# A change to a kernel

A Trainium2 kernel in raw Bass. Each change is traced through the code before it is run; then its result is given, and at the end why.

## The inputs

From the reference program:

~~~python
kernel_name = 'mk_lm_tower_d4_tok_ids768_r4_a88902'
~~~

The reference program's inputs, by name, type and shape:

~~~text
x: int32 [16, 128]
L0_tok_token_emb_table: float32 [119547, 192]
L0_tok_token_type_emb_table: float32 [2, 192]
L0_tok_full_position_emb_table: float32 [128, 192]
L0_attn_Wq: float32 [192, 192]
L0_attn_bq: float32 [192]
L0_attn_Wk: float32 [192, 192]
L0_attn_bk: float32 [192]
L0_attn_Wv: float32 [192, 192]
L0_attn_bv: float32 [192]
L0_ffn_router_w: float32 [16, 192]
L0_ffn_w1: float32 [192, 3072]
L0_ffn_w2: float32 [3072, 192]
L1_attn_norm_w: float32 [192]
L1_attn_norm_b: float32 [192]
L1_attn_in_w: float32 [768, 192]
L1_attn_conv_w: float32 [384, 4]
L1_attn_conv_b: float32 [384]
L1_attn_xproj_w: float32 [44, 384]
L1_attn_dt_w: float32 [384, 12]
L1_attn_dt_b: float32 [384]
L1_attn_A_log: float32 [384, 16]
L1_attn_D: float32 [384]
L1_attn_out_w: float32 [192, 384]
L1_ffn_Wr: float32 [8, 192]
L1_ffn_W1: float32 [8, 768, 192]
L1_ffn_b1: float32 [8, 768]
L1_ffn_W2: float32 [8, 192, 768]
L1_ffn_b2: float32 [8, 192]
L1_ffn_sW1: float32 [768, 192]
L1_ffn_sb1: float32 [768]
L1_ffn_sW2: float32 [192, 768]
L1_ffn_sb2: float32 [192]
L2_attn_w_qkv: float32 [576, 192]
L2_attn_b_qkv: float32 [576]
L2_attn_w_proj: float32 [192, 192]
L2_attn_b_proj: float32 [192]
L2_ffn_P: float32 [8, 192, 16]
L2_ffn_C: float32 [8, 64, 16]
L2_ffn_W1: float32 [8, 64, 16, 32]
L2_ffn_b1: float32 [8, 64, 32]
L2_ffn_W2: float32 [8, 64, 32, 16]
L2_ffn_b2: float32 [8, 64, 16]
L2_ffn_G1: float32 [128, 64]
L2_ffn_g1b: float32 [64]
L2_ffn_G2: float32 [64, 192]
L2_ffn_g2b: float32 [192]
L3_attn_w_qkv: float32 [192, 2304]
L3_attn_scale: float32 [12]
L3_attn_w_out: float32 [768, 192]
L3_attn_b_out: float32 [192]
L3_ffn_switch_w: float32 [192, 8]
L3_ffn_switch_b: float32 [8]
L3_ffn_w1: float32 [8, 192, 768]
L3_ffn_b1: float32 [8, 768]
L3_ffn_w2: float32 [8, 768, 192]
L3_ffn_b2: float32 [8, 192]
~~~

## The kernel

This version passes the check below. Parts that the changes do not touch are left out, as marked.

~~~python
from contextlib import ExitStack
import concourse.bass as bass
from concourse import mybir
F32 = mybir.dt.float32
BF16 = mybir.dt.bfloat16
I32 = mybir.dt.int32
U32 = mybir.dt.uint32
U8 = mybir.dt.uint8
I16 = mybir.dt.int16
BF16_ONE = 0x3F80
ALU = mybir.AluOpType
ACT = mybir.ActivationFunctionType
AX = mybir.AxisListType
P = 128
NB = 16
D = 192
DC = 96
NG = 4
GS = NB // NG
GT = GS * P
# ... lines 21 to 25 left out
class Chain:
    def __init__(self, eng, sem):
        self.eng, self.sem, self.base, self.n = eng, sem, 0, 0
    def round(self, i, per_round, before=0):
        assert self.n == before
        self.base, self.n = before + i * per_round, 0
        self.per_round = per_round
    def end_round(self, before=0):
        assert self.n == self.per_round, self.n
        self.n = before
    def after(self, rounds):
        self.base, self.n = rounds * self.per_round, 0
    def step(self, ins):
        self.n += 1
        ins.then_inc(self.sem, 1)
        self.eng.wait_ge(self.sem, self.base + self.n)
# ... lines 42 to 52 left out
    def sb(self, name, shape, dt=F32):
        return self.ctx.enter_context(self.nc.sbuf_tensor(f"{self.name}_{name}", shape, dt))
# ... lines 55 to 63 left out
def embed_stage(nc, m, a):
    with Stage(nc, "emb") as s:
# ... lines 66 to 72 left out
        base, second = s.sb("base", [P, NB, D]), s.sb("second", [P, NB, D])
# ... lines 74 to 77 left out
        q_turned = s.sb("q_turned", [DC, 2, NW], BF16)
        q_row = s.sb("q_row", [P, NW])
# ... lines 80 to 90 left out
        def _(sp):
# ... lines 92 to 100 left out
            sp.dma_start(m.q_turned, q_turned[:]).then_inc(q_out, 16)
            sp.dma_start(m.q_row, q_row[:]).then_inc(q_out, 16)
# ... lines 103 to 127 left out
        def _(act):
# ... lines 129 to 134 left out
            for c in range(2):
                last = nc.scalar.activation(q_turned[:, c, :], q_ps[c][0:DC, :], ACT.Copy)
            last.then_inc(q_kept, 1)
            act.wait_ge(q_rows, 1)
            nc.scalar.activation(q_row[:].rearrange("p (n t) -> p n t", n=2), row_ps[:, :, 0:4 * DC], ACT.Copy)\
# ... lines 140 to 145 left out
        def _(v):
# ... lines 147 to 164 left out
            for b in range(NB):
                last = nc.vector.scalar_tensor_tensor(base[:, b, :], types[:, 0, :], seg_is[:, 0, b:b + 1], pos[:],
                                                      ALU.mult, ALU.add)
            c.step(last)
            v.wait_ge(second_ready, 1)
            c.step(nc.vector.tensor_tensor(base[:], base[:], second[:], ALU.add))
# ... lines 171 to 177 stand in the diff
    c.step(nc.vector.tensor_tensor(work, work, var, ALU.mult))
    c.step(nc.vector.tensor_scalar(work, work, -0.5, 0.5, ALU.mult, ALU.add))
    c.step(nc.vector.tensor_tensor(work, work, rstd, ALU.mult))
    c.step(nc.vector.tensor_tensor(rstd, rstd, work, ALU.add))
def exp_steps(nc, c, x, n, p, bits):
    c.step(nc.vector.tensor_scalar(x, x, -87.0, None, ALU.max))
    c.step(nc.vector.tensor_scalar(n, x, 1.44269504, RND, ALU.mult, ALU.add))
    c.step(nc.vector.tensor_scalar(n, n, -RND, None, ALU.add))
    c.step(nc.vector.scalar_tensor_tensor(x, n, -LN2_HI, x, ALU.mult, ALU.add))
    c.step(nc.vector.scalar_tensor_tensor(x, n, -LN2_LO, x, ALU.mult, ALU.add))
    c.step(nc.vector.tensor_scalar(p, x, 1.0 / 5040, None, ALU.mult))
    for inverse in (720, 120, 24, 6, 2, 1):
        c.step(nc.vector.scalar_tensor_tensor(p, p, 1.0 / inverse, x, ALU.add, ALU.mult))
# ... lines 191 to 201 stand in the diff
        rstd = s.sb("rstd", [P, NB])
        turned = [s.psum(f"turned{i}", [P, 2, 512]) for i in range(RING)]
        route_ps = [s.psum(f"route_ps{i}", [P, 512]) for i in range(2)]
        if router is not None:
            wr = s.sb("wr", [DC if wide is None else P, 2, n_routes])
# ... lines 207 to 213 left out
        if gate is not None:
            gate.tiles(s, HB)
        block = s.block()
        def half(k):
            return slice(k * HB, (k + 1) * HB)
        @block.sync
        def _(sp):
            if router is not None:
                sp.dma_start(wr[:], a[router]).then_inc(w_in, 16)
# ... lines 223 to 227 left out
            for dst, array, done in ahead:
                sp.dma_start(dst, a[array] if isinstance(array, str) else array).then_inc(done, 16)
        @block.vector
        def _(v):
            c = Chain(v, dve)
            def spread(k):
# ... lines 234 to 242 stand in the diff
                c.step(nc.vector.tensor_tensor(var[:, at], stats[:, at, 2], stats[:, at, 5], ALU.add))
                c.step(nc.vector.tensor_tensor(apart[:, at], apart[:, at], apart[:, at], ALU.mult))
                c.step(nc.vector.tensor_scalar(var[:, at], var[:, at], 1.0 / D, LN_EPS, ALU.mult, ALU.add))
                c.step(nc.vector.scalar_tensor_tensor(var[:, at], apart[:, at], 0.25, var[:, at], ALU.mult, ALU.add))
                v.sem_inc(var_ready, 1)
# ... lines 248 to 256 left out
            def rows(g):
                at = slice(g * GS, (g + 1) * GS)
                for t in range(g * GS, g * GS + GS // 2):
                    last = nc.vector.tensor_scalar(m.xn[:, t, :], src[:, t, :], rstd[:, t:t + 1], shifted[:, t:t + 1],
# ... lines 261 to 282 left out
            if tail is not None:
                tail(v)
        @block.tensor
        def _(pe):
            def turn(g):
# ... lines 288 to 291 left out
                for t in range(g * GS, (g + 1) * GS):
                    at, x = slice(t % GS * P, (t % GS + 1) * P), m.xn[:, t, :]
                    bank = turned[g % RING]
                    if wide is None:
# ... lines 296 to 301 left out
            def routes(g):
# ... lines 303 to 305 left out
                for t in range(g * GS, (g + 1) * GS):
                    for c in range(2):
                        at = (t % GS) * n_routes
                        rows_c = DC if wide is None else (P, D - P)[c]
                        last = nc.tensor.matmul(route_ps[g % 2][:, at:at + n_routes],
                                                (m.xt if wide is None else wide)[0:rows_c, c, t * P:(t + 1) * P],
                                                wr[0:rows_c, c, :], start=(c == 0), stop=(c == 1))
                last.then_inc(routed, 1)
            if router is not None:
                pe.wait_ge(w_in, 16)
            for g in range(NG):
                turn(g)
                if router is not None and g:
                    routes(g - 1)
            if router is not None:
                routes(NG - 1)
        @block.scalar
        def _(act):
            def keep_logits(g):
                act.wait_ge(routed, g + 1)
                nc.scalar.activation(m.logits[:, g * GS:(g + 1) * GS, 0:n_routes],
                                     route_ps[g % 2][:, 0:GS * n_routes].rearrange("p (t e) -> p t e", e=n_routes),
# ... lines 328 to 331 left out
            def keep_cols(g):
                act.wait_ge(turned_ready, g + 1)
                if wide is None:
                    nc.scalar.activation(m.xt[:, :, g * GT:(g + 1) * GT], turned[g % RING][0:DC], ACT.Copy)\
                        .then_inc(cols_ready, 1)
                else:
                    cols = slice(g * GT, (g + 1) * GT)
                    nc.scalar.activation(wide[:, 0, cols], turned[g % RING][:, 0], ACT.Copy)
                    for row in (0, D - P):
                        last = nc.scalar.activation(wide[row:row + D - P, 1, cols], turned[g % RING][0:D - P, 1],
                                                    ACT.Copy)
                    last.then_inc(cols_ready, 1)
            def rows(g):
                act.wait_ge(scaled, g * GS // HB + 1)
                for t in range(g * GS + GS // 2, (g + 1) * GS):
                    last = nc.scalar.activation(m.xn[:, t, :], src[:, t, :], ACT.Identity, bias=shifted[:, t:t + 1],
# ... lines 348 to 352 left out
            for g in range(NG):
# ... lines 354 to 357 left out
                    for j in range(NG // 2, NG):
                        rows(j)
                if router is not None and g:
                    keep_logits(g - 1)
            if router is not None:
                keep_logits(NG - 1)
# ... lines 364 to 370 stand in the diff
        gain = s.sb("gain", [P, D])
        shift = s.sb("shift", [P, D])
        turned = [s.psum(f"turned{i}", [P, 2, 512]) for i in range(RING)]
        names = "w_in dve var_ready std_ready scaled second_ready std2_ready y_rows act_rows rows_ready turned_ready cols_ready"
        (w_in, dve, var_ready, std_ready, scaled, second_ready, std2_ready, y_rows, act_rows, rows_ready, turned_ready,
         cols_ready) = (s.sem(n) for n in names.split())
        block = s.block()
        def half(k):
            return slice(k * HB, (k + 1) * HB)
# ... lines 380 to 382 left out
        def _(sp):
            sp.dma_start(gain[:], a[affine[0]]).then_inc(w_in, 16)
            sp.dma_start(shift[:], a[affine[1]]).then_inc(w_in, 16)
            for dst, array, done in ahead:
# ... lines 387 to 389 left out
            for g in range(NG):
                pool.wait_ge(y_rows, g + 1)
                pool.wait_ge(act_rows, g + 1)
                nc.gpsimd.tensor_tensor(m.h[:, group(g)], m.h[:, group(g)], y[:, group(g)], ALU.add)
        @block.vector
        def _(v):
# ... lines 396 to 404 stand in the diff
                c.step(nc.vector.tensor_tensor(plain[:, at], stats[:, at, 2], stats[:, at, 5], ALU.add))
                c.step(nc.vector.tensor_tensor(apart[:, at], apart[:, at], apart[:, at], ALU.mult))
                c.step(nc.vector.tensor_scalar(plain[:, at], plain[:, at], 1.0 / D, None, ALU.mult))
                c.step(nc.vector.scalar_tensor_tensor(plain[:, at], apart[:, at], 0.25, plain[:, at], ALU.mult, ALU.add))
                c.step(nc.vector.tensor_scalar(var[:, at], plain[:, at], LN_EPS, None, ALU.add))
                v.sem_inc(var_ready, 1)
# ... lines 411 to 462 left out
        def _(act):
            def rows(g):
                act.wait_ge(scaled, g * GS // HB + 1)
# ... lines 466 to 482 left out
class Gate:
    def __init__(self, E, top, soft_first, bias=None, keep_probs=False, keep_rank=False):
        self.E, self.top, self.soft_first, self.bias = E, top, soft_first, bias
        self.keep_probs, self.keep_rank = keep_probs, keep_rank
    def tiles(self, s, n):
        E = self.E
        self.n = n
        self.top_v = s.sb("top_v", [P, n])
        self.e, self.rank, self.whole, self.part = (s.sb(x, [P, n, E]) for x in ("e", "rank", "whole", "part"))
        self.bits = s.sb("bits", [P, n, E], I32)
        self.work = s.sb("work", [P, n, E, E])
        self.bias_sb = s.sb("bias", [P, E])
    def rank_steps(self, nc, c, vals):
        E = self.E
        for e in range(E):
# ... lines 498 to 500 left out
            if e + 1 < E:
                last = nc.vector.tensor_tensor(self.work[:, :, e, e + 1:E], vals[:, :, e + 1:E],
                                               vals[:, :, e:e + 1].to_broadcast([P, self.n, E - 1 - e]), ALU.is_gt)
        c.step(last)
        c.step(nc.vector.tensor_reduce(self.rank[:], self.work[:], AX.X, ALU.add))
    def steps(self, nc, c, m, at):
        E, full = self.E, [P, self.n, self.E]
        lg, share, top_v, e, rank = m.logits[:, at, 0:E], m.gate[:, at, 0:E], self.top_v, self.e, self.rank
# ... lines 509 to 524 left out
        if self.keep_probs:
            c.step(nc.vector.tensor_reduce(m.prob_max[:, at], e[:], AX.X, ALU.max))
            c.step(nc.vector.tensor_copy(m.chosen[:, at], rank[:]))
        else:
            c.step(nc.vector.tensor_reduce(top_v[:], share, AX.X, ALU.add))
            c.step(nc.vector.reciprocal(top_v[:], top_v[:]))
# ... lines 531 to 536 stand in the diff
    first = [sum(tiles[:e]) for e in range(E)]
    owner = [e for e in range(E) for _ in range(tiles[e])]
    REST = D - P
    with Stage(nc, name) as s:
        ht = [s.sb(f"ht{i}", [P, GT]) for i in range(NHT)]
        up = [s.psum(f"up{i}", [P, 512]) for i in range(NUP)]
# ... lines 543 to 545 left out
        dn_ready, dn_added = s.sem("dn_ready"), s.sem("dn_added")
        dve = s.sem("dve")
        gate.tiles(s, HB)
# ... lines 549 to 555 left out
        def _(pe):
            def up_products(g, p):
                cols = slice(g * GT, (g + 1) * GT)
                for f in (2 * p, 2 * p + 1):
# ... lines 560 to 562 left out
                    nc.tensor.matmul(up[k % NUP][:], w1_sb[:, 0, f, :], wide[:, 0, cols], start=True, stop=False)
                for f in (2 * p, 2 * p + 1):
                    rows = slice(REST * (f % 2), REST * (f % 2 + 1))
                    nc.tensor.matmul(up[(g * NT + f) % NUP][:], w1_sb[rows, 1, f, :], wide[rows, 1, cols],
                                     start=False, stop=True).then_inc(up_ready, 1)
            def down_products(g, e):
                x = g * E + e
                pe.wait_ge(h_ready, g * NT + first[e] + tiles[e])
                if x >= 2:
                    pe.wait_ge(dn_added, x - 1)
# ... lines 573 to 588 left out
        def _(act):
            for g in range(NG):
                for f in range(NT):
                    k = g * NT + f
                    act.wait_ge(up_ready, k + 1)
                    if k >= NHT:
                        old = k - NHT
                        act.wait_ge(dn_ready, old // NT * E + owner[old % NT] + 1)
                    nc.scalar.activation(ht[k % NHT][:], up[k % NUP][:], func).then_inc(h_ready, 1)
        @block.vector
        def _(v):
            c = Chain(v, dve)
            c.step(nc.vector.memset(gate.work[:], 0.0))
            for k in range(2):
                gate.steps(nc, c, m, slice(k * HB, (k + 1) * HB))
            for g in range(NG):
                for e in range(E):
                    x = g * E + e
                    v.wait_ge(dn_ready, x + 1)
                    v.wait_ge(dn_added, x)
                    for t in range(g * GS, (g + 1) * GS):
# ... lines 610 to 615 stand in the diff
W1_COLS, W2_COLS = 2 * F3 * P, (F3 + 1) * D
XRING, ORING = 6, 4
EARLY = 2
XW = D + 1
def grouped_stage(nc, m, a, w):
    with Stage(nc, "gr") as s:
# ... lines 622 to 631 left out
        ahead = s.sb("ahead", [P, E3, NB], BF16)
        total = s.sb("total", [P, E3], BF16)
        n_tiles, ends, starts = (s.sb(n, [P, E3]) for n in ("n_tiles", "ends", "starts"))
# ... lines 635 to 653 left out
        (placed, tiles_known, counted, split, cleared, scattered, turned, kept_x,
         homed, w1_ready, w2_ready, up_ready, h_ready, dn_ready, o_ready, s_up, s_h, s_dn, s_added, dve) = (s.sem(n) for n in (
             "placed tiles_known counted split cleared scattered turned kept_x "
             "homed w1_ready w2_ready up_ready h_ready dn_ready o_ready s_up s_h s_dn s_added dve").split())
        rows_in = [s.sem(f"rows_in{i}") for i in range(XRING)]
        stored = [s.sem(f"stored{i}") for i in range(ORING)]
        back = [s.sem(f"back{b}") for b in range(NB)]
# ... lines 661 to 664 left out
        def _(sp):
# ... lines 666 to 674 left out
            for b in range(NB):
                sp.dma_start(brought[:, b], o_rows[b]).then_inc(back[b], 16)
# ... lines 677 to 716 left out
        def _(pe):
# ... lines 718 to 726 left out
            def shared_down(g):
                pe.wait_ge(s_h, F3 * (g + 1))
                for t in range(GS):
                    j = g * GS + t
                    if j >= 2:
                        pe.wait_ge(s_added, j - 1)
# ... lines 733 to 766 left out
            flat = [x[:].rearrange("p e t -> p (e t)") for x in (picked_bf, ahead)]
# ... lines 768 to 771 left out
            for g in range(EARLY):
# ... lines 773 to 775 left out
            shared_down(EARLY - 1)
            pe.wait_ge(s_added, GS * EARLY)
# ... lines 778 to 787 left out
            for g in range(EARLY, NG):
                shared_up(g)
                if g > EARLY:
# ... lines 791 to 793 left out
        def _(act):
# ... lines 795 to 803 left out
            for g in range(EARLY):
# ... lines 805 to 812 left out
            for g in range(EARLY, NG):
                keep_shared(g)
        @block.vector
        def _(v):
# ... lines 817 to 828 left out
            c.step(nc.vector.tensor_tensor(ahead[:], upto[:], picked[:], ALU.subtract))
# ... lines 830 to 835 left out
            c.step(nc.vector.tensor_tensor_scan(ends[:], m.ones[:, 0:E3], n_tiles[:], 0.0, ALU.mult, ALU.add))
            c.step(nc.vector.tensor_tensor(starts[:], ends[:], n_tiles[:], ALU.subtract))
# ... lines 838 to 847 left out
            c.step(nc.vector.tensor_tensor(past[:], along(tiles[:], 2, ids), along(ends[0:1, :], 1, ids), ALU.is_ge))
# ... lines 849 to 856 left out
            def add_shared(g):
                for t in range(GS):
                    j = g * GS + t
                    v.wait_ge(s_dn, j + 1)
                    nc.vector.scalar_tensor_tensor(m.h[:, j, :], dn[j % 2][:, 0:D], 0.2, m.h[:, j, :],
                                                   ALU.mult, ALU.add).then_inc(s_added, 1)
# ... lines 863 to 875 left out
            for g in range(EARLY):
# ... lines 877 to 880 left out
                    keep_x(i + 1)
                if i:
                    keep_o(i - 1)
            keep_o(NT3 - 1)
            for b in range(NB):
                v.wait_ge(back[b], 16)
# ... lines 887 to 894 stand in the diff
KEY_OF = (0, 0, 1)
RET_GROUPS = (4, 4, 4, 2, 2)
def retention_stage(nc, m, w, scratch):
    ends = [sum(RET_GROUPS[:i + 1]) - 1 for i in range(len(RET_GROUPS))]
    with Stage(nc, "ret") as s:
        wq, wk, wkv, bq, bk, bkv, decay, mean_w, w_in = (w.wq, w.wk, w.wkv, w.bq, w.bk, w.bkv, w.decay, w.mean_w,
# ... lines 901 to 909 left out
        back = s.sb("back", [P, NB, D])
# ... lines 911 to 920 left out
        def batches(i):
            return slice(ends[i] + 1 - RET_GROUPS[i], ends[i] + 1)
        @block.sync
        def _(sp):
            for i in range(len(ends)):
                sp.wait_ge(normed, i + 1)
                for b in range(NB)[batches(i)]:
                    sp.dma_start(scratch[b:b + 1].rearrange("b h s d -> s (b h) d"), o[:, b]).then_inc(stored, 16)
                sp.wait_ge(stored, 16 * (ends[i] + 1))
                sp.dma_start(back[:, batches(i), :], scratch[batches(i)].rearrange("b h s d -> b (h s d)")
                             .rearrange("b (s e) -> s b e", e=D)).then_inc(back_in, 16)
        @block.tensor
        def _(pe):
# ... lines 934 to 970 left out
            def turn(b):
                pe.wait_ge(ot_kept, b + 1)
                pe.wait_ge(o_added, b)
                pe.wait_ge(mean_kept, sum(e <= b - 1 for e in ends))
                pe.wait_ge(eps_added, sum(e <= b - 2 for e in ends))
# ... lines 976 to 983 left out
            def variances(i):
                n = RET_GROUPS[i] * H0
                pe.wait_ge(rsq_ready, i + 1)
                pe.wait_ge(o_added, min(ends[i] + 2, NB))
# ... lines 988 to 992 left out
            for b in range(NB):
                scores(b)
                if b - 1 in ends:
                    means(ends.index(b - 1))
                if b - 2 in ends:
                    variances(ends.index(b - 2))
# ... lines 999 to 1004 left out
            means(len(ends) - 1)
            variances(len(ends) - 1)
        @block.scalar
        def _(act):
# ... lines 1009 to 1027 left out
            for b in range(NB):
                if b - 2 in ends:
                    roots(ends.index(b - 2))
# ... lines 1031 to 1033 left out
            roots(len(ends) - 1)
        @block.vector
        def _(v):
# ... lines 1037 to 1056 left out
            def sums(i):
                n = RET_GROUPS[i]
                v.wait_ge(o_added, ends[i] + 1)
                nc.vector.tensor_reduce(rs[:, 0:n], o[:, batches(i)], AX.X, ALU.add).then_inc(rs_ready, 1)
            def centre(i):
                n = RET_GROUPS[i]
                heads = [P, n, H0, HD0]
                x, part = o[:, batches(i)], sq[:, 0:n]
# ... lines 1065 to 1071 left out
            def scaled(i):
                n = RET_GROUPS[i]
                heads = [P, n, H0, HD0]
                x = o[:, batches(i)]
                spread = o_ps[:, 432:432 + n * H0].rearrange("p (b h) -> p b h", h=H0)
                v.wait_ge(var_ready, i + 1)
                nc.vector.tensor_scalar(var[:, 0:n], spread, LN_EPS, None, ALU.add).then_inc(eps_added, 1)
                v.wait_ge(std_ready, i + 1)
                c.step(nc.vector.reciprocal(inv[:, 0:n], std[:, 0:n]))
                newton_steps(nc, c, inv[:, 0:n], var[:, 0:n], std[:, 0:n])
                nc.vector.tensor_tensor(x, x, along(inv[:, 0:n], 3, heads), ALU.mult).then_inc(normed, 1)
            def add_back(i):
                v.wait_ge(back_in, 16 * (i + 1))
                nc.vector.tensor_tensor(m.h[:, batches(i), :], m.h[:, batches(i), :], back[:, batches(i), :], ALU.add)
            for x in kv:
                last = nc.vector.memset(x[:, 2 * D:], 0.0)
            last.then_inc(padded, 1)
            v.wait_ge(w_in, 128)
            biased(0)
            for b in range(NB):
                decayed(b)
                if b - 1 in ends:
                    centre(ends.index(b - 1))
                if b - 2 in ends:
                    scaled(ends.index(b - 2))
                if b - 4 in ends:
                    add_back(ends.index(b - 4))
                if b + 1 < NB:
                    biased(b + 1)
                gather(b)
                if b in ends:
                    sums(ends.index(b))
# ... lines 1104 to 1112 stand in the diff
E7, F7 = 8, 6
N_ABOVE = 3
def switch_stage(nc, m, a):
    with Stage(nc, "sw") as s:
        w1 = s.sb("w1", [P, 2, E7 * F7, P])
        w2 = s.sb("w2", [P, E7 * F7, D])
        b1 = s.sb("b1", [P, E7 * F7])
        b2 = s.sb("b2", [P, E7, D])
        base = s.sb("base", [P, E7])
# ... lines 1122 to 1126 left out
        wide = s.sb("wide", [P, NB * D])
        above = [wide[:].bitcast(BF16)[:, i * T:(i + 1) * T] for i in range(N_ABOVE)]
# ... lines 1129 to 1140 left out
        y = wide[:].rearrange("p (t d) -> p t d", d=D)
# ... lines 1142 to 1145 left out
        HB = NB // 2
# ... lines 1147 to 1159 left out
        def _(sp):
# ... lines 1161 to 1163 left out
            sp.dma_start(base[:], a["slot_base"]).then_inc(consts_in, 16)
# ... lines 1165 to 1186 left out
        def _(pool):
            nc.gpsimd.memset(zero[:], 0.0).then_inc(zeroed, 1)
            for b in range(NB):
                pool.wait_ge(placed, b // HB + 1)
# ... lines 1191 to 1200 left out
        def _(pe):
            nc.tensor.transpose(col_ps[0:NB, 0:P], m.prob_max[:], m.ident[:]).then_inc(turned, 1)
            pe.wait_ge(zeroed, 1)
            for k in range(2):
                nc.tensor.matmul(cnt_ps[k][:, 0:HB * E7], m.ones[0:SLOT_P, :], zero[:, 0:HB * E7], start=True,
                                 stop=False)
            for i in range(2 * NB):
                k, j = divmod(i, NB)
                pe.wait_ge(compared, i + 1)
                for t in range(HB):
                    at = (k * HB + t) * P
                    last = nc.tensor.matmul(cnt_ps[k][:, t * E7:(t + 1) * E7], above[i % N_ABOVE][:, at:at + P],
                                            route[:, j, :], start=False,
                                            stop=(j == NB - 1 and t == HB - 1))
# ... lines 1215 to 1269 left out
        def _(v):
# ... lines 1271 to 1275 left out
            c.step(nc.vector.tensor_tensor(count[:], m.chosen[:], along(base[:], 1, full), ALU.mult))
            c.step(nc.vector.tensor_reduce(start[:], count[:], AX.X, ALU.add))
            v.wait_ge(key_in, 16)
            def compare(i):
# ... lines 1280 to 1283 left out
                lo, hi, at = k * HB * P, (k + 1) * HB * P, j * P
# ... lines 1285 to 1294 left out
            def place(k):
                at = slice(k * HB, (k + 1) * HB)
                chosen = m.chosen[:, at, :]
                v.wait_ge(counted, (k + 1) * NB)
                c.step(nc.vector.tensor_tensor(count[:, at].rearrange("p t e -> p (t e)"), cnt_ps[k][:, 0:HB * E7],
# ... lines 1300 to 1359 left out
NSP = 2 * QP
# ... lines 1361 to 1371 left out
    def step(self, ins):
        self.need(self.mark(ins))
# ... lines 1374 to 1390 left out
def split_w1(nc, v, w, h):
    x, part = w.w1[:, h], [p[:, h] for p in w.w1_part]
    base = 3 * h
    v.wait_ge(w.w1_in[h], 16)
    nc.vector.tensor_copy(part[0], x).then_inc(w.split_own, 1)
    v.wait_ge(w.split_own, base + 1)
    nc.vector.tensor_tensor(x, x, part[0], ALU.subtract).then_inc(w.split_own, 1)
    v.wait_ge(w.split_own, base + 2)
    nc.vector.tensor_copy(part[1], x).then_inc(w.split_own, 1)
    v.wait_ge(w.split_own, base + 3)
    nc.vector.tensor_tensor(part[2], x, part[1], ALU.subtract).then_inc(w.w1_split, 1)
def codes_stage(nc, m, a, w):
    with Stage(nc, "cod") as s:
# ... lines 1404 to 1416 left out
        wt = [s.sb(f"wt{i}", [P, 2 * NSP, GT], BF16) for i in range(2)]
# ... lines 1418 to 1454 left out
        def _(sp):
            for dst, src in ((sel_z[:].bitcast(I16), "sel_z"),
                             (sel_g[:].bitcast(I16), "sel_g"), (b2, "S_b2"), (b2d[:], "S_b2d"), (b1[:], "S_b1"), (w2[:], "S_w2"),
                             (g1[:], "S_g1"), (g1b[:], "S_g1b"), (g2[:], "S_g2")):
                sp.dma_start(dst, a[src]).then_inc(w_in, 16)
# ... lines 1460 to 1489 left out
        def _(pe):
# ... lines 1491 to 1549 left out
            def unit(g, k, j):
# ... lines 1551 to 1561 left out
                nc.tensor.matmul(gate[j][:], sel_g[:, code, :], wt[g % 2][:, 2 * (QP * (k // HT) + j) + half, :],
                                 start=True, stop=True).then_inc(gate_ready, 1)
            def down(step):
                g, k = step // STEPS, step % STEPS
                half = k // HT
                if k % HT == 0:
                    pe.wait_ge(comb_kept, step // HT)
                    for q in range(2 * NPART):
                        for j in range(QP):
                            n = 2 * (QP * half + j) + q % 2
                            nc.tensor.matmul(comb[32 * j:32 * j + 32, :], b2_part[q // 2][:, n, :],
                                             wt[g % 2][:, n, :], start=(q == 0), stop=False)
# ... lines 1574 to 1639 left out
        def _(act):
            def keep(n, dst, src, func=ACT.Copy, bias=0.0):
                act.wait_ge(misc_ready, n + 1)
                nc.scalar.activation(dst, src, func, bias=bias).then_inc(misc_kept, 1)
            def keep_first(n, dst, src):
                act.wait_ge(first_ready, n + 1)
                nc.scalar.activation(dst, src(first_bank[n % len(first_bank)]), ACT.Copy).then_inc(first_kept, 1)
# ... lines 1647 to 1650 left out
            def turned_to(g, t):
                return wt[g % 2][:, :, t * P:(t + 1) * P]
# ... lines 1653 to 1875 left out
def s_l2ffn(nc, m, a):
    with Stage(nc, "codw") as s:
# ... lines 1878 to 1886 left out
        norm_stage(nc, m, a, "n5", ahead=[
            (w.w1[:, 0], a["S_w1"][:, 0], w.w1_in[0]), (w.proj[:], "S_proj", w.p_in), (w.codes[:], "S_codes", w.p_in),
            (w.sel_w[:].bitcast(I16), "sel_w", w.p_in), (w.w1[:, 1], a["S_w1"][:, 1], w.w1_in[1])],
            tail=lambda v: split_w1(nc, v, w, 0))
# ... lines 1891 to 1915 left out
def mamba_stage(nc, m, w):
    NIT = ROUNDS_M * DS
    with Stage(nc, "mam") as s:
        in_w, conv_w, conv_b, xproj, dt_w, dt_b = w.in_w, w.conv_w, w.conv_b, w.xproj, w.dt_w, w.dt_b
        decay, skip, out_w, pick, w_in = w.decay, w.skip, w.out_w, w.pick, w.w_in
# ... lines 1921 to 1990 left out
        def _(pool):
# ... lines 1992 to 2011 left out
            for r in range(ROUNDS_M):
                for n in range(DS):
# ... lines 2014 to 2024 left out
                    if r + 1 < ROUNDS_M:
                        late = 3 if r % 2 else 0
                        if n == 6 + late:
                            c_residue(r + 1)
                        if n == 9 + late:
# ... lines 2030 to 2036 left out
        def _(pe):
# ... lines 2038 to 2101 left out
            for r in range(ROUNDS_M):
                g, odd = r // 2, r % 2
                base = uses_before(r)
                for n in range(DS):
                    it = r * DS + n
                    if r + 1 < ROUNDS_M:
                        late = 3 if odd else 0
                        if odd and 1 <= n < 4:
                            misc_turn(base + IN_AT + n - 1)
                            in_product(g + 1, n - 1, misc[:], misc_ready)
                        if 1 + late <= n < 4 + late:
                            misc_turn(conv_use(r) + n - 1 - late)
                            conv(r + 1, n - 1 - late, misc[:], misc_ready)
                        if n == 4 + late:
                            misc_turn(conv_use(r) + MC)
                            project(r + 1, misc[:], misc_ready)
                        if 5 + late <= n < 8 + late:
                            misc_turn(conv_use(r) + MC + 1 + n - 5 - late)
                            to_dt(r + 1, n - 5 - late, misc[:], misc_ready)
                        if not odd and 8 <= n < 11:
                            misc_turn(base + Z_USE + n - 8)
                            in_product(g, MC + n - 8, misc[:], misc_ready)
                        if not odd and g and 11 <= n < 13:
                            misc_turn(base + OUT_USE + n - 11)
# ... lines 2126 to 2137 left out
        def _(act):
# ... lines 2139 to 2191 left out
            for r in range(ROUNDS_M):
                odd, base = r % 2, uses_before(r)
                for n in range(DS):
# ... lines 2195 to 2197 left out
                    if r + 1 < ROUNDS_M:
                        late = 3 if odd else 0
                        if odd and 1 <= n < 4:
                            keep_pre(n - 1, misc[:], misc_ready, misc_kept, base + IN_AT + n - 1)
                        if 1 + late <= n < 4 + late:
                            keep_u(r + 1, n - 1 - late, misc[:], misc_ready, misc_kept, conv_use(r) + n - 1 - late)
                        if n == 4 + late:
                            keep_dbl(r + 1, misc[:], misc_ready, misc_kept, conv_use(r) + MC)
                        if 5 + late <= n < 8 + late:
                            keep_dt(r + 1, n - 5 - late, misc[:], misc_ready, misc_kept,
                                    conv_use(r) + MC + 1 + n - 5 - late)
                        if n == 7 + late:
                            mid_c(r + 1)
                        if n == 8 + late:
                            act.wait_ge(misc_kept, conv_use(r) + 2 * MC + 1)
                            exp_of_soft(r + 1)
                        if n == 9 + late:
                            log_of_soft(r + 1)
                        if not odd and 8 <= n < 11:
                            keep_z(n - 8, base + Z_USE + n - 8)
        @block.vector
        def _(v):
# ... lines 2220 to 2259 left out
            for r in range(ROUNDS_M):
                for n in range(DS):
# ... lines 2262 to 2271 left out
                    if r + 1 < ROUNDS_M:
                        late = 3 if r % 2 else 0
                        if n == 11 + late - r % 2:
                            to_delta(r + 1)
                        if n == 12 + late - r % 2:
# ... lines 2277 to 2282 left out
def s_l1attn(nc, m, a):
    with Stage(nc, "mamw") as s:
# ... lines 2285 to 2291 left out
        w.w_in = s.sem("w_in")
        twice_normed_stage(nc, m, a, "n2", ("M_norm_w", "M_norm_b"), ahead=[
# ... lines 2294 to 2306 left out
def attention_stage(nc, m, a, w):
    BH = 3
    with Stage(nc, "att") as s:
        wq, wk, wv, wo, bo, scale, diag, w_in = w.wq, w.wk, w.wv, w.wo, w.bo, w.scale, w.diag, w.w_in
# ... lines 2311 to 2323 left out
        wide = s.psum("wide", [P, 4, 512])
# ... lines 2325 to 2370 left out
        def _(pe):
            def q_and_k(b):
# ... lines 2373 to 2376 left out
                for n, wqk in enumerate((wq, wk)):
                    for i in range(HP):
                        for c in range(2):
                            last = nc.tensor.matmul(wide[:, 2 * n + i // BH, (i % BH) * P:(i % BH + 1) * P],
# ... lines 2381 to 2393 left out
            def dots(b):
                pe.wait_ge(qk_copied, b + 1)
                for n in range(4):
                    nc.tensor.matmul(wide[:, n, 0:BH * P], m.ident[:], diag[:].rearrange("p i t -> p (i t)"),
                                     start=True, stop=False)
                for i in range(HP):
                    for j in range(2):
                        rows = slice(HD3 * j, HD3 * (j + 1))
                        nc.tensor.matmul(wide[:, 2 * j + i // BH, (i % BH) * P:(i % BH + 1) * P],
# ... lines 2403 to 2406 left out
            def turn(b):
                pe.wait_ge(probs_ready, b + 1)
                pe.wait_ge(dots_ready, min(b + 4, NB))
                for n in range(H3):
                    last = nc.tensor.transpose(wide[:, n // BH, (n % BH) * P:(n % BH + 1) * P], probs[b % 2][:, n, :],
# ... lines 2412 to 2449 left out
        def _(act):
            def keep_qkv(b):
                act.wait_ge(q_ready, b + 1)
                for i in range(HP):
                    nc.scalar.activation(q[:, i, :], wide[:, i // BH, (i % BH) * P:(i % BH + 1) * P], ACT.Copy,
                                         scale=scale[:, i:i + 1])
                nc.scalar.activation(k_sb[:].rearrange("p (n i) t -> p n (i t)", n=2), wide[:, 2:4, 0:BH * P],
# ... lines 2457 to 2460 left out
            def keep_dots(b):
# ... lines 2462 to 2465 left out
                nc.scalar.activation(neg[b % NRING][:].rearrange("p (n i) t -> p n (i t)", n=4), wide[:, :, 0:BH * P],
# ... lines 2467 to 2480 left out
            def keep_turned(b):
                act.wait_ge(pt_ready, b + 1)
                nc.scalar.activation(pt[:].rearrange("p (n i) t -> p n (i t)", n=4), wide[:, :, 0:BH * P], ACT.Copy)\
# ... lines 2484 to 2562 left out
def s_l3attn(nc, m, a):
    with Stage(nc, "attw") as s:
# ... lines 2565 to 2568 left out
        w.w_in = s.sem("w_in")
        norm_stage(nc, m, a, "n6", ahead=[
# ... lines 2571 to 2592 left out
def quant_qkv_stage(nc, m, a, z):
    N, NACC = NQ8 // 2, 3
    with Stage(nc, "qq") as s:
# ... lines 2596 to 2615 left out
        def _(pe):
# ... lines 2617 to 2624 left out
            def products(t):
# ... lines 2626 to 2628 left out
                for n in range(2):
                    for c in range(2):
                        last = nc.tensor.matmul(acc[t % NACC][:, n, 0:N], xt[t % 2][:, c, :],
                                                z.wt[:, c, n * N:(n + 1) * N], start=(c == 0), stop=(c == 1))
# ... lines 2633 to 2648 left out
        def _(v):
# ... lines 2650 to 2658 left out
            c.step(nc.vector.tensor_scalar(z.acc_row[:], z.w_row[:, 0:NQ8], x_scale[:, 0:1], None, ALU.mult))
# ... lines 2660 to 2690 left out
def quant_heads_stage(nc, m, a, z):
    NH, W = H0, HG * P
    with Stage(nc, "qh") as s:
# ... lines 2694 to 2829 left out
        def _(v):
# ... lines 2831 to 2857 left out
            def rest(b):
# ... lines 2859 to 2887 left out
            for b in range(NB):
# ... lines 2889 to 2891 left out
                rest(b)
# ... lines 2893 to 2895 left out
def quant_out_stage(nc, m, a, z):
    with Stage(nc, "qo") as s:
# ... lines 2898 to 2906 left out
        w_in, maxed, shared, c8_ready, turned, copied, multiplied, summed, dve = (
            s.sem(n) for n in "w_in maxed shared c8_ready turned copied multiplied summed dve".split())
# ... lines 2909 to 2917 left out
        def _(pe):
# ... lines 2919 to 2926 left out
            def products(t):
# ... lines 2928 to 2931 left out
                for c in range(2):
                    last = nc.tensor.matmul(acc[g % 2][:, t % GS, 0:D], ct[t % 2][:, c, :], z.wt[:, c, NQ8:NW],
# ... lines 2934 to 2949 left out
        def _(v):
# ... lines 2951 to 2963 left out
            c.step(nc.vector.tensor_scalar(out_row[:], z.w_row[:, NQ8:NW], s_ctx[:, 0:1], None, ALU.mult))
# ... lines 2965 to 2976 left out
def s_l2attn(nc, m, a):
    with Stage(nc, "quant") as s:
        z = Quant()
        z.x_int = s.sb("x_int", [P, NB, D], BF16)
        z.wt = s.sb("wt", [DC, 2, NW], BF16)
        z.w_row = s.sb("w_row", [P, NW])
        z.acc_row, z.bias_row, z.requant_row = (s.sb(n, [P, NQ8]) for n in ("acc_row", "bias_row", "requant_row"))
        z.qkv = s.sb("qkv", [P, NB, NQ8])
        z.ctx = s.sb("ctx", [P, NB, D])
# ... lines 2986 to 2992 stand in the diff
        quant_out_stage(nc, m, a, z)
def consts():
    import numpy as np
    i = np.arange(P)
    c = {
# ... lines 2998 to 3018 left out
        for at in C_ROWS:
# ... lines 3020 to 3022 left out
    for name, which in (("sel_z", 0), ("sel_w", 1)):
# ... lines 3024 to 3034 left out
    for E in (8, 16):
        t = (np.arange(E)[None, :] < np.arange(E)[:, None]).astype(np.float32)
        c[f"tie{E}"] = np.broadcast_to(t, (P, E, E)).copy()
    return c
def layout(x):
# ... lines 3040 to 3068 left out
    def split_rows(w):
        rest = np.concatenate([w[P:], w[P:]], 0)
        return np.stack([w[:P], rest], 1)
    L["L0_router"] = split_rows(x["L0_ffn_router_w"].T)
# ... lines 3073 to 3133 left out
    for at in C_ROWS:
# ... lines 3135 to 3147 left out
def s_l3ffn(nc, m, a):
    norm_stage(nc, m, a, "n7", router="L3_router", n_routes=8, gate=Gate(8, 1, True, bias="L3_rb", keep_probs=True))
    switch_stage(nc, m, a)
def s_embed(nc, m, a):
    embed_stage(nc, m, a)
def s_l0attn(nc, m, a):
    with Stage(nc, "retw") as s:
        w = Loads()
        w.wq, w.wk = s.sb("wq", [DC, 2, HG * P]), s.sb("wk", [DC, 2, KG * P])
        w.wkv = s.sb("wkv", [DC, 2, 2 * D])
# ... lines 3158 to 3164 stand in the diff
        retention_stage(nc, m, w, m.scratch)
def s_l0ffn(nc, m, a):
    tiles = [1] * 8 + [2] * 8
    with Stage(nc, "x1w") as s:
# ... lines 3169 to 3175 stand in the diff
    with Stage(nc, "grw") as s:
        w = Loads()
        w.w1 = s.sb("w1", [KX, E3, W1_COLS])
        w.w2 = s.sb("w2", [P, E3, W2_COLS])
        w.sw1, w.sw2 = s.sb("sw1", [DC, 2, F3, P]), s.sb("sw2", [P, F3, D])
# ... lines 3181 to 3185 left out
        norm_stage(nc, m, a, "n3", router="L1_router", n_routes=8, gate=Gate(8, 2, False, keep_rank=True), ahead=[
# ... lines 3187 to 3196 left out
def tower(nc, a, out, stages):
    m = Held()
    m.out = out
    with Stage(nc, "held") as s:
        m.h = s.sb("h", [P, NB, D])
        m.xw = s.sb("xw", [P, NB, XW])
        m.xn = m.xw[:, :, 0:D]
        m.xt = s.sb("xt", [DC, 2, T])
        m.ident = s.sb("ident", [P, P])
        m.ones = s.sb("ones", [P, P])
        m.bf_ident = s.sb("bf_ident", [P, P], BF16)
        m.logits = s.sb("logits", [P, NB, 16])
# ... lines 3209 to 3214 stand in the diff
        m.q_turned = nc.dram_tensor("q_turned", [DC, 2, NW], BF16).ap()
        m.q_row = nc.dram_tensor("q_row", [P, NW], F32).ap()
        m.slot_scratch = nc.dram_tensor("slot_scratch", [NT3 * P, XW], F32).ap()
        m.home_scratch = nc.dram_tensor("home_scratch", [2 * T + NT3 * P, D], F32).ap()
        m.key_scratch = nc.dram_tensor("key_scratch", [NB, P], F32).ap()
        for stage in stages:
# ... lines 3221 to 3233 left out
~~~

## The check

Each version is built for the chip and then run in the instruction-level simulator with its race detector on. The run must end, and the outputs must be finite and agree with the reference within bounds. A version can fail by a data race, a semaphore race, a deadlock, NaN or inf, wrong values, a read of memory that it has not written, or a refusal by the build. The simulator fills memory that was never written with NaN and refuses most reads of bytes that still belong to an earlier tile.

## Change 1, to the kernel above

~~~diff
--- before.py
+++ after.py
@@ -171,7 +171,8 @@
             for g in range(NG):
                 at = slice(g * GS, (g + 1) * GS)
                 v.wait_ge(rows_in[g], 16 * GS)
-                last = nc.vector.tensor_tensor(m.h[:, at], m.h[:, at], base[:, at], ALU.add)
+                c.step(nc.vector.tensor_tensor(m.h[:, at], m.h[:, at], base[:, at], ALU.add))
+                last = row_stats(nc, m, g * GS, (g + 1) * GS)
             c.step(last)
 def newton_steps(nc, c, rstd, var, work):
     c.step(nc.vector.tensor_tensor(work, rstd, rstd, ALU.mult))
@@ -191,11 +192,11 @@
     c.step(nc.vector.tensor_scalar(bits, n, float(1 << 23), float(127 << 23), ALU.mult, ALU.add))
     c.step(nc.vector.scalar_tensor_tensor(x, p, 1.0, bits.bitcast(F32), ALU.add, ALU.mult))
 def norm_stage(nc, m, a, name, src=None, router=None, n_routes=0, affine=None, add_src=False, ahead=(), gate=None,
-               wide=None, tail=None):
+               wide=None, tail=None, carried=False):
     src = m.h if src is None else src
     HB, RING = NB // 2, 3
     with Stage(nc, name) as s:
-        stats = s.sb("stats", [P, NB, 6])
+        stats = m.stats if carried else s.sb("stats", [P, NB, 6])
         mean, apart, shifted = (s.sb(n, [P, NB]) for n in ("mean", "apart", "shifted"))
         var = s.sb("var", [P, NB])
         std = s.sb("std", [P, NB])
@@ -234,9 +235,10 @@
                 at = half(k)
                 if add_src:
                     c.step(nc.vector.tensor_tensor(m.h[:, at], m.h[:, at], src[:, at], ALU.add))
-                for t in range(k * HB, (k + 1) * HB):
-                    last = nc.vector.bn_stats(stats[:, t, :], src[:, t, :])
-                c.step(last)
+                if not carried:
+                    for t in range(k * HB, (k + 1) * HB):
+                        last = nc.vector.bn_stats(stats[:, t, :], src[:, t, :])
+                    c.step(last)
                 even, odd = stats[:, at, 1], stats[:, at, 4]
                 c.step(nc.vector.tensor_tensor(apart[:, at], even, odd, ALU.subtract))
                 c.step(nc.vector.tensor_tensor(mean[:, at], even, odd, ALU.add))
@@ -364,7 +366,7 @@
 def twice_normed_stage(nc, m, a, name, affine, ahead=()):
     HB, RING = NB // 2, 3
     with Stage(nc, name) as s:
-        stats = s.sb("stats", [P, NB, 6])
+        stats = m.stats
         mean, apart, shifted, var, std, rstd, plain, second, std2, rstd2 = (
             s.sb(n, [P, NB]) for n in "mean apart shifted var std rstd plain second std2 rstd2".split())
         y = s.sb("y", [P, NB, D])
@@ -396,9 +398,6 @@
             c = Chain(v, dve)
             def spread(k):
                 at = half(k)
-                for t in range(k * HB, (k + 1) * HB):
-                    last = nc.vector.bn_stats(stats[:, t, :], m.h[:, t, :])
-                c.step(last)
                 even, odd = stats[:, at, 1], stats[:, at, 4]
                 c.step(nc.vector.tensor_tensor(apart[:, at], even, odd, ALU.subtract))
                 c.step(nc.vector.tensor_tensor(mean[:, at], even, odd, ALU.add))
@@ -531,6 +530,10 @@
             c.step(nc.vector.tensor_tensor(share, share, along(top_v[:], 2, full), ALU.mult))
 class Loads:
     pass
+def row_stats(nc, m, t0, t1):
+    for t in range(t0, t1):
+        last = nc.vector.bn_stats(m.stats[:, t, :], m.h[:, t, :])
+    return last
 def experts_stage(nc, m, a, name, tiles, func, w1_sb, w2_sb, w_in, wide, gate):
     E, NT, NUP, NHT = len(tiles), sum(tiles), 4, 28
     AHEAD, HB = NT // 2, NB // 2
@@ -610,6 +613,9 @@
                         last = nc.vector.scalar_tensor_tensor(m.h[:, t, :], dn[x % 2][:, t % GS, 0:D],
                                                               m.gate[:, t, e:e + 1], m.h[:, t, :], ALU.mult, ALU.add)
                     last.then_inc(dn_added, 1)
+                v.wait_ge(dn_added, (g + 1) * E)
+                last = row_stats(nc, m, g * GS, (g + 1) * GS)
+            c.step(last)
 E3, F3 = 8, 6
 NT3 = 2 * NB + E3
 KX = DC + 1
@@ -887,8 +893,13 @@
                 for k in range(2):
                     c.step(nc.vector.scalar_tensor_tensor(m.h[:, b, :], brought[:, b, k], share[k][:, b:b + 1],
                                                           m.h[:, b, :], ALU.mult, ALU.add))
+                if b < GS * EARLY:
+                    row_stats(nc, m, b, b + 1)
             for g in range(EARLY, NG):
                 add_shared(g)
+                v.wait_ge(s_added, GS * (g + 1))
+                last = row_stats(nc, m, g * GS, (g + 1) * GS)
+            c.step(last)
 H0, HD0 = 12, 16
 HG, HJ = 3, 4
 KG = 2
@@ -1104,9 +1115,13 @@
             last = len(ends) - 1
             centre(last)
             scaled(last)
-            for i in range(len(ends)):
-                if ends[i] + 4 >= NB:
-                    add_back(i)
+            late = [i for i in range(len(ends)) if ends[i] + 4 >= NB]
+            rest = batches(late[0]).start
+            row_stats(nc, m, 0, rest)
+            for i in late:
+                add_back(i)
+                at = batches(i)
+                c.step(row_stats(nc, m, at.start, at.stop))
 CAP = int(1.25 * T / 8)
 SLOT_P, SLOT_T = 108, 3
 SLOTS = SLOT_P * SLOT_T
@@ -2986,7 +3001,7 @@
         z.s_qkv, z.x0, z.neg_x0, z.x0_15, z.half, z.inv_x0 = (
             s.sb(n, [P, 1]) for n in ("s_qkv", "x0", "neg_x0", "x0_15", "half", "inv_x0"))
         z.b_row, z.w_in = s.sb("b_row", [P, NQ8]), s.sem("w_in")
-        norm_stage(nc, m, a, "n4", ahead=((z.wt[:], m.q_turned, z.w_in), (z.w_row[:], m.q_row, z.w_in),
+        norm_stage(nc, m, a, "n4", carried=True, ahead=((z.wt[:], m.q_turned, z.w_in), (z.w_row[:], m.q_row, z.w_in),
                                           (z.b_row[:], "Q_b", z.w_in)))
         quant_qkv_stage(nc, m, a, z)
         quant_heads_stage(nc, m, a, z)
@@ -3158,7 +3173,7 @@
         w.bq, w.bk, w.bkv = s.sb("bq", [P, HG]), s.sb("bk", [P, KG]), s.sb("bkv", [P, 2 * D])
         w.decay, w.mean_w = s.sb("decay", [P, P]), s.sb("mean_w", [P, P])
         w.w_in = s.sem("w_in")
-        norm_stage(nc, m, a, "n0", ahead=[
+        norm_stage(nc, m, a, "n0", carried=True, ahead=[
             (x[:], n, w.w_in) for x, n in ((w.wq, "L0_wq"), (w.bq, "L0_bq"), (w.wk, "L0_wk"), (w.bk, "L0_bk"),
                                            (w.wkv, "L0_wkv"), (w.bkv, "L0_bkv"), (w.decay, "decay"),
                                            (w.mean_w, "mean_w"))])
@@ -3169,7 +3184,7 @@
         w1_sb, w2_sb = s.sb("w1", [P, 2, sum(tiles), P]), s.sb("w2", [P, sum(tiles), D])
         wide = s.sb("wide", [P, 2, T])
         w_in = s.sem("w_in")
-        norm_stage(nc, m, a, "n1", router="L0_router", n_routes=16, wide=wide,
+        norm_stage(nc, m, a, "n1", router="L0_router", n_routes=16, wide=wide, carried=True,
                    ahead=((w1_sb[:], "L0_w1", w_in), (w2_sb[:], "L0_w2", w_in)))
         experts_stage(nc, m, a, "x1", tiles, ACT.Gelu_apprx_tanh, w1_sb, w2_sb, w_in, wide, Gate(16, 8, True))
 def s_l1ffn(nc, m, a):
@@ -3209,6 +3224,7 @@
         m.gate = s.sb("gate", [P, NB, 16])
         m.prob_max = s.sb("prob_max", [P, NB])
         m.chosen = s.sb("chosen", [P, NB, 8])
+        m.stats = s.sb("stats", [P, NB, 6])
         m.scratch = nc.dram_tensor("heads_scratch", [NB, H0, P, HD0], F32).ap()
         m.b_scratch = nc.dram_tensor("b_scratch", [2, 2 * DS, MT], F32).ap()
         m.gate_scratch = nc.dram_tensor("gate_scratch", [2, 2, HT, ET, QD, GT], F32).ap()
~~~

### Trace

1. The hunks in order.
- `embed_stage`: the add into `m.h` for group g is now stepped, then `row_stats` writes `m.stats` rows 4g..4g+3; `last` is the last bn_stats.
- `norm_stage`: new `carried` flag; `stats` becomes `m.stats`, and the bn_stats loop with its step is skipped.
- `twice_normed_stage`: `stats = m.stats`, with the bn_stats loop and step removed.
- New function `row_stats`: bn_stats from `m.h[:, t, :]` to `m.stats[:, t, :]`, with no increment inside; it returns the last instruction.
- `experts_stage`: after each g, a wait on `dn_added`, then `row_stats`; one step at the end.
- `grouped_stage`: `row_stats` per b below 8, then per group for g = 2, 3, then a step.
- `retention_stage`: the tail loop over late `add_back` calls gains `row_stats`.
- `s_l2attn`, `s_l0attn` and `s_l0ffn`: `carried=True` for n4, n0 and n1.
- `tower`: `m.stats` [P, 16, 6] F32.

2. Embed. Does bn_stats read rows that the add has not finished writing? `c.step(nc.vector.tensor_tensor(m.h[:, at], m.h[:, at], base[:, at], ALU.add))` increments and then waits on the chain semaphore. At g=0 rows 0..3 are complete before bn_stats 0..3. At g=2 rows 8..11 are stepped before they are read, and at g=3 the same holds for 12..15. The next group's add touches other rows. After the loop, `c.step(last)` waits on the bn_stats of row 15, and the Vector queue is FIFO, as the Trainium skill's PSUM page puts it. `last` carries no other increment here. The embed hunk is ordered.

3. `norm_stage` with `carried`. Who writes `m.stats` before `even, odd = stats[:, at, 1], stats[:, at, 4]`? For n0 it is embed, all 16 rows. For n1 it is retention, rows 0..rest-1 plus the late batches. For n2 it is experts, g = 0..3, which is 16 rows. For n4 it is grouped, b = 0..7 and g = 2, 3, again 16 rows. n3, n5, n6 and n7 keep their own loop, since `carried` is false there. The removed step drops one increment of `dve`, but `Chain.step` counts its own `n`, so later waits shift with it. Outside the `if`, nothing printed in `spread` uses that `last`. The order across stages rests on the end of a Stage, whose lines are left out. Nothing printed rewrites `m.h` between a producer and its norm.

4. Experts. `last.then_inc(dn_added, 1)` fires once per x. After g=0 the value is E=16, and the new wait is `(0 + 1) * E` = 16. After g=1 it is 32, and after g=3 it is 64. The count waits for exactly the accumulation just issued, so bn_stats reads finished rows. The next g writes different rows of `m.h`. The final `c.step(last)` attaches to the last bn_stats, which has no earlier increment. The values agree at every trip.

5. Grouped. For b below 8 each `scalar_tensor_tensor` into `m.h[:, b, :]` is stepped, so `row_stats(nc, m, b, b + 1)` comes after a wait on k=1. Were the shared adds for rows 0..7 made earlier? EARLY=2 covers groups 0 and 1; the call itself lies in lines left out, though PE's `pe.wait_ge(s_added, GS * EARLY)` needs 8 increments by then. For g=2, `add_shared(2)` brings `s_added` to 12 and the wait asks `GS * 3` = 12. For g=3 both are 16. Rows 8..15 also had their stepped `brought` adds before that. The reads follow the last writers.

6. Retention, first the batch arithmetic. RET_GROUPS is (4, 4, 4, 2, 2), so `ends` = [3, 7, 11, 13, 15]. In the loop `b - 4 in ends` holds at b=7 (i=0), b=11 (i=1) and b=15 (i=2). The late ones satisfy `ends[i] + 4 >= 16`: 13 gives 17 and 15 gives 19, so late = [3, 4]. `batches(3)` = slice(12, 14), so rest=12. `batches(4)` = slice(14, 16). All 16 rows of `m.stats` are written, with no gap.

7. Retention, `row_stats(nc, m, 0, 12)`. Rows 0..11 were written by `add_back(0..2)`, none of which carries an increment. Is there a later wait that covers them? `scaled(last)` runs `c.step(nc.vector.reciprocal(...))`, issued on Vector after `add_back(2)` at b=15, and Vector is FIFO. The wait on that later instruction's completion covers the earlier adds. The `newton_steps` steps follow as well. This read closes on the reciprocal's step.

8. Retention, the late loop. At i=3, `add_back(3)` is
`v.wait_ge(back_in, 16 * (i + 1))`
`nc.vector.tensor_tensor(m.h[:, batches(i), :], m.h[:, batches(i), :], back[:, batches(i), :], ALU.add)`.
The body is printed in full; the next line is `for x in kv:`. It has no `c.step`, no `then_inc` and no wait after it. The next Vector instruction is the bn_stats of t=12 from `row_stats(nc, m, at.start, at.stop)`, which reads `m.h[:, 12, :]`, bytes the add is writing; t=13 reads the tail of that output. The only step is `c.step(row_stats(...))`, after the reads.

9. Does anything else order that pair? `back_in` is waited before the add and orders only the DMA. Issue order on the queue is all that remains. The Trainium skill's page on VectorE states that the drain after an op does not make a same-engine read-after-write safe: without a semaphore, the following op was measured to read the tail stale. Nothing sits between the add and the bn_stats of row 12; only one bn_stats sits between the add and that of row 13. The same happens at i=4 with rows 14 and 15. The step after i=3 orders that batch's bn_stats before `add_back(4)`, not the add before its own readers. The old tail had no reader after `add_back` inside the stage, so the missing increment did no harm there. This is an unordered write and read of the same SBUF bytes.

10. Remaining places. `m.stats` grows the held area by 16*6*4 = 384 bytes per partition; norm stages that carry it drop the same amount, and the total cannot be formed from the printed lines. bn_stats takes SBUF source and destination with [P, 192] in and [P, 6] out, the same shapes as the removed call. `row_stats` is defined at module level, so every caller finds it at run time. `rest` and `late` are local names, and `last` there is an integer used only by `centre` and `scaled`.

11. Weighing. One fault stands: in `retention_stage`, `row_stats` reads `m.h` rows 12..13 and 14..15 directly after an unsignalled add that writes them. It holds on every schedule, since both instructions are always adjacent on Vector with no wait between. Stale statistics could also make values wrong, but a race detector would meet the unordered pair first. The forecast is a data race in the retention stage.

Verdict before the run: it fails with a data race (chance of passing: 4 in 100).

### Result

The version failed with a data race.

~~~text
RaceCondition: Single-core race (core 0)
READ(held_h) without proper synchronization with prior op WRITE(held_h) which is DVE instruction #267, but this READ is only synchronized with DVE instructions through #253.
Prior Instruction I-1919 : DVE TensorTensor wait:S[ret_back_in]>=64 out=[dt.float32@held_h_set+2304:[[3072, 128], [1, 384]]] in=[dt.float32@held_h_set+2304:[[3072, 128], [1, 384]], dt.float32@ret_back_set+2304:[[3072, 128], [1, 384]]] op=AluOpType.add 
Current Instruction I-1920 : DVE BNStats out=[dt.float32@held_stats_set+72:[[96, 128], [1, 6]]] in=[dt.float32@held_h_set+2304:[[3072, 128], [1, 192]]] 
~~~

## Trying a fix

Step 8 found this fault. Prior I-1919, DVE #267, is `add_back(3)`, waiting for `ret_back_in` at 64; current I-1920 is BNStats of row 12, at offset 2304 of `held_h`. Its wait reaches only #253. Each late add needs its own chain step before its `row_stats`.

~~~diff
--- before.py
+++ after.py
@@ -1094,5 +1094,6 @@
             def add_back(i):
                 v.wait_ge(back_in, 16 * (i + 1))
-                nc.vector.tensor_tensor(m.h[:, batches(i), :], m.h[:, batches(i), :], back[:, batches(i), :], ALU.add)
+                return nc.vector.tensor_tensor(m.h[:, batches(i), :], m.h[:, batches(i), :], back[:, batches(i), :],
+                                               ALU.add)
             for x in kv:
                 last = nc.vector.memset(x[:, 2 * D:], 0.0)
@@ -1120,5 +1121,5 @@
             row_stats(nc, m, 0, rest)
             for i in late:
-                add_back(i)
+                c.step(add_back(i))
                 at = batches(i)
                 c.step(row_stats(nc, m, at.start, at.stop))
~~~

Each late add now increments the chain semaphore and Vector waits for it before the statistics of rows 12..13 and 14..15. The early calls ignore the returned instruction and stay covered by the steps in `scaled(last)`. The two extra counts follow the same chain that the tail already used, and no space is added. The remaining risk is a later stage that the race hid; the waits printed in experts and grouped cover their readers. Chance of passing: 91 in 100.

The patched version passed the check.

The run confirms that the two late steps close the reported race and that no later stage fails the check; the patched version was not run on a chip. The patch cures the fault and keeps the whole change. Vector now waits out each late add before its statistics, which is the order needed. "the waits printed in experts and grouped cover their readers" goes too far for rows 0..7: their `add_shared` calls are left out.

## Why change 1 failed

The rule is the Trainium skill's VectorE page: a Vector instruction's drain does not make a same-engine read-after-write safe, and AWS's compiler treats such a read as needing a semaphore. Before the change the late `add_back` calls had no reader of those rows later in the stage; the bn_stats stood in the next norm.

Whether a chip would read stale bytes here is not settled: the page measured stale tails for a `tensor_copy` directly after its writer. For this add and bn_stats that is not run; row 12, read directly after the add, is the head of its output, and row 13, the add's tail, has one bn_stats between, which that page measured as enough to remove the staleness.

The trace in hindsight. Step 8 decided the case, and step 9 gave the right rule. Step 7's closing, that the reciprocal's step covers `add_back(0..2)`, is borne out: the report passes over rows 0..11, and the patched version leaves `row_stats(nc, m, 0, rest)` alone and passes. That pass also bears out the readings of experts, grouped and the carried statistics. Step 3 rested on the left-out end of a Stage, and step 5 on the left-out call of `add_shared` for groups 0 and 1, both said openly.

To carry over. When a change puts a Vector reader behind a Vector write, check that the writer, or a Vector instruction issued after it and before the reader, increments a semaphore on completion and that Vector waits for that count before the read, as step 7 found for rows 0..11, or for a count that another engine raises after waiting for it, or that an explicit drain stands between the two; a step placed after the reader does not order the pair.
